# A change to a kernel

A Trainium2 kernel in Tile for eight cores. Each change is traced through the code before it is run; then its result is given, and at the end why.

## The inputs

From the reference program:

~~~python
kernel_name = 'mk_hybrid_d1_jaxref_r8_004daf'
~~~

The reference program's inputs, by name, type and shape, before any split over the cores:

~~~text
L0_attn_a_x: bfloat16 [4, 1024, 256]
L0_attn_a_w_qkv: bfloat16 [256, 768]
L0_attn_a_w_out: bfloat16 [256, 256]
L0_attn_a_ln_scale: bfloat16 [16]
L0_attn_a_ln_bias: bfloat16 [16]
L0_attn_b_delta: bfloat16 [256, 16, 1]
L0_attn_b_alpha: bfloat16 [256, 16, 1]
L0_attn_b_beta: bfloat16 [256, 16, 1]
L0_attn_b_gamma: bfloat16 [256, 16]
L0_ffn_gate_w: bfloat16 [16, 256]
L0_ffn_w1: bfloat16 [16, 352, 256]
L0_ffn_w2: bfloat16 [16, 256, 176]
L0_ffn_shared_w1: bfloat16 [704, 256]
L0_ffn_shared_w2: bfloat16 [256, 352]
~~~

## The kernel

This version passes the check below.

~~~python
import ml_dtypes
import numpy as np
import concourse.bass as bass
import concourse.tile as tile
from concourse import mybir
F32 = mybir.dt.float32
BF16 = mybir.dt.bfloat16
ACT = mybir.ActivationFunctionType
ALU = mybir.AluOpType
AX = mybir.AxisListType
GROUPS = [list(range(8))]
EPS = 1e-5
def input_shard_spec():
    return {}
def _tables():
    i = np.arange(128)
    ident = np.eye(128)
    same = (i[:, None] // 16) == (i[None, :] // 16)
    cen = ident - same / 16.0
    blk = same / 16.0
    hsel = ((i[:, None] // 16) == np.arange(8)[None, :]) / 16.0
    rep = (i[:, None] == (i[None, :] % 16)).astype(np.float64)
    even = ((i // 16) % 2 == 0).astype(np.float64)[:, None]
    tri = (i[None, :] >= i[:, None]).astype(np.float64)
    small = np.concatenate([ident, cen, blk, rep, even, 1 - even, hsel, tri], axis=1)
    inv = 1.0 / 10000.0 ** (np.arange(0, 16, 2, dtype=np.float32) / np.float32(16))
    ang = np.arange(1024, dtype=np.float32)[None, :] * inv[i % 8][:, None].astype(np.float32)
    sign = np.where((i % 16) < 8, -1.0, 1.0)[:, None]
    rope = np.concatenate([np.cos(ang), np.sin(ang) * sign], axis=1)
    return small.astype(ml_dtypes.bfloat16), rope.astype(ml_dtypes.bfloat16)
def kernel(tc: tile.TileContext, ins: dict, outs: list) -> None:
    nc = tc.nc
    x_in = ins["L0_attn_a_x"]
    wqkv = ins["L0_attn_a_w_qkv"]
    wout_in = ins["L0_attn_a_w_out"]
    out = outs[0]
    small_np, rope_np = _tables()
    small_d = nc.inline_tensor(small_np, name="tbl_small")
    rope_d = nc.inline_tensor(rope_np, name="tbl_rope")
    pid = nc.sync.partition_id()
    bat = pid % 4
    hf = pid // 4
    from contextlib import ExitStack
    with ExitStack() as st:
        cst = st.enter_context(tc.tile_pool(name="cst", bufs=1))
        wk = st.enter_context(tc.tile_pool(name="wk", bufs=2))
        pl = st.enter_context(tc.tile_pool(name="pl", bufs=4))
        ps = st.enter_context(tc.tile_pool(name="ps", bufs=1, space=bass.MemoryType.PSUM))
        dr = st.enter_context(tc.tile_pool(name="dr", bufs=1, space=bass.MemoryType.DRAM))
        def psum(tag, shape, dt=F32):
            return ps.tile(shape, dt, tag=tag, bufs={"s": 2, "f": 1, "o": 2}[tag], name="ps_" + tag)
        NOSYNC = mybir.DependencyInfo(mybir.DependencyClass.NoSync, mybir.DependencyReason.DATA)
        def behind(inst, earlier):
            tc.add_manual_dep(inst.ins, earlier.ins.name, NOSYNC, reason="issue order")
            return inst
        last = {}
        xb = cst.tile([128, 8, 256], BF16, name="xb")
        xv = x_in.rearrange("b (t p) d -> b p t d", p=128)
        for h in range(2):
            nc.sync.dma_start(
                out=xb[:, 4 * h : 4 * h + 4, :],
                in_=xv[bass.ds(bat, 1), :, 4 * h : 4 * h + 4, :].rearrange("o p t d -> (o p) t d"),
            )
            if h == 0:
                wsl = cst.tile([128, 2, 3, 128], BF16, name="wsl")
                wv = wqkv.rearrange("(k p) (s f c) -> f k p s c", p=128, s=3, f=2)
                for k in range(2):
                    nc.sync.dma_start(
                        out=wsl[:, k, :, :],
                        in_=wv[bass.ds(hf, 1), k, :, :, :].rearrange("o p s c -> (o p) s c"),
                    )
        small = cst.tile([128, 650], BF16, name="small")
        nc.scalar.dma_start(out=small[:], in_=small_d[:, :])
        rope = cst.tile([128, 2, 1024], BF16, name="rope")
        rv_ = rope_d[:, :].rearrange("p (s n) -> p s n", s=2)
        for c in range(2):
            nc.scalar.dma_start(out=rope[:, :, 512 * c : 512 * c + 512], in_=rv_[:, :, 512 * c : 512 * c + 512])
        ident, cen, blk, rep = (small[:, 128 * j : 128 * j + 128] for j in range(4))
        hsel = small[:, 514:522]
        tri = small[:, 522:650]
        lnp = cst.tile([128, 2], BF16, name="lnp")
        nc.vector.memset(lnp[:], 0.0)
        nc.gpsimd.dma_start(out=lnp[0:16, 0:1], in_=ins["L0_attn_a_ln_scale"][:].unsqueeze(1))
        nc.gpsimd.dma_start(out=lnp[0:16, 1:2], in_=ins["L0_attn_a_ln_bias"][:].unsqueeze(1))
        epst = cst.tile([128, 1], F32, name="epst")
        nc.vector.memset(epst[:], EPS)
        mhalf = cst.tile([128, 2], F32, name="mhalf")
        nc.vector.memset(mhalf[:], -0.5)
        nc.scalar.preload_act_table(ACT.Sqrt)
        w1 = ins["L0_ffn_w1"].rearrange("e o h -> (e o) h")
        w1T = cst.tile([128, 2, 5632], BF16, name="w1T")
        sw1T = cst.tile([128, 2, 704], BF16, name="sw1T")
        gwT = cst.tile([128, 2, 16], BF16, name="gwT")
        w2f = wk.tile([128, 16, 2, 176], BF16, name="w2f", tag="wide", bufs=2)
        w2n = wk.tile([128, 2, 22, 128], BF16, name="w2n", tag="wide", bufs=2)
        w2T = cst.tile([128, 22, 256], BF16, name="w2T")
        sw2f = cst.tile([128, 2, 384], BF16, name="sw2f")
        sw2T = cst.tile([128, 3, 256], BF16, name="sw2T")
        w1R = cst.tile([128, 2, 2, 6, 128], BF16, name="w1R")
        wout = cst.tile([128, 2, 256], BF16, name="wout")
        xres = cst.tile([128, 2, 2, 256], BF16, name="xres")
        dab = cst.tile([128, 2, 4, 16], BF16, name="dab")
        def load_weights():
            nc.gpsimd.memset(sw2f[:, :, 352:384], 0.0)
            nc.sync.dma_start_transpose(out=gwT[:], in_=ins["L0_ffn_gate_w"][:, :])
            nc.sync.dma_start_transpose(out=sw1T[:], in_=ins["L0_ffn_shared_w1"][:, :])
            nc.sync.dma_start(out=w2f[:], in_=ins["L0_ffn_w2"].rearrange("e (p k) i -> p e k i", k=2))
            nc.sync.dma_start(
                out=sw2f[:, :, 0:352], in_=ins["L0_ffn_shared_w2"].rearrange("(p k) i -> p k i", k=2)
            )
            for q in range(4):
                nc.sync.dma_start_transpose(
                    out=w1T[:, :, 1408 * q : 1408 * q + 1408], in_=w1[1408 * q : 1408 * q + 1408, :]
                )
            for k in range(2):
                nc.gpsimd.tensor_copy(out=w2n[:, k, 0:16, :], in_=w2f[:, :, k, 0:128])
                for kk in range(2):
                    nc.gpsimd.tensor_copy(
                        out=w2n[:, k, 16 + 3 * kk : 19 + 3 * kk, :].rearrange("p s (e j) -> p s e j", e=8),
                        in_=w2f[:, 8 * kk : 8 * kk + 8, k, 128:176].rearrange("p e (s j) -> p s e j", s=3),
                    )
            for k in range(2):
                nc.sync.dma_start_transpose(
                    out=sw2T[:, :, 128 * k : 128 * k + 128], in_=sw2f[:, k, :]
                )
                nc.sync.dma_start_transpose(
                    out=w2T[:, :, 128 * k : 128 * k + 128],
                    in_=w2n[:, k, :, :].rearrange("p t c -> p (t c)"),
                )
            for a in range(2):
                for tt in range(2):
                    for bb in range(2):
                        nc.sync.dma_start(
                            out=xres[64 * bb : 64 * bb + 64, a, tt, :],
                            in_=x_in[2 * tt + bb, bass.ds(pid * 64 + 512 * a, 64), :],
                        )
            nc.sync.dma_start(out=wout[:], in_=wout_in.rearrange("(k p) e -> p k e", p=128))
            for j, nm in enumerate(("delta", "alpha", "beta")):
                nc.sync.dma_start(
                    out=dab[:, :, j, :], in_=ins["L0_attn_b_" + nm].rearrange("(k p) n o -> p k (n o)", p=128)
                )
            nc.sync.dma_start(
                out=dab[:, :, 3, :], in_=ins["L0_attn_b_gamma"].rearrange("(k p) n -> p k n", p=128)
            )
        def load_weights2():
            w1Tv = w1T[:].rearrange("p k (e o) -> p k e o", e=16)
            for k in range(2):
                for g in range(2):
                    for kk in range(2):
                        o = 176 * g + 128
                        behind(nc.gpsimd.tensor_copy(
                            out=w1R[:, k, g, 3 * kk : 3 * kk + 3, :].rearrange("p s (e j) -> p s e j", e=8),
                            in_=w1Tv[:, k, 8 * kk : 8 * kk + 8, o : o + 48].rearrange("p e (s j) -> p s e j", s=3),
                        ), last["sq1"])
        def transposes_done():
            for d, src in (
                (0, w1T[:, 0, 0:5632:1408]), (4, w2T[:, 21, 0:256:128]), (6, sw2T[:, 2, 0:256:128]),
                (8, sw1T[:, 0, 0:1]), (9, gwT[:, 0, 0:1]),
            ):
                n = src.shape[1]
                behind(nc.gpsimd.tensor_copy(out=recv[0][:, 0, d : d + n], in_=src), last["sq0"])
        dg = cst.tile([128, 4, 2, 128], BF16, name="dg")
        def conv_kernel():
            sg2 = cst.tile([128, 2, 2, 16], F32, name="sg2")
            behind(nc.scalar.activation(out=sg2[:], in_=dab[:, :, 0:2, :], func=ACT.Tanh, scale=0.5), last["sil"])
            nc.gpsimd.tensor_scalar(out=sg2[:], in0=sg2[:], scalar1=0.5, scalar2=0.5, op0=ALU.mult, op1=ALU.add)
            pp = cst.tile([128, 2, 16], F32, name="pp")
            qq = cst.tile([128, 2, 16], F32, name="qq")
            ww = cst.tile([128, 4, 2, 16], F32, name="ww")
            nc.gpsimd.tensor_mul(out=pp[:], in0=sg2[:, :, 0, :], in1=sg2[:, :, 1, :])
            nc.gpsimd.tensor_scalar(out=qq[:], in0=pp[:], scalar1=-1.0, scalar2=1.0, op0=ALU.mult, op1=ALU.add)
            nc.gpsimd.tensor_mul(out=pp[:], in0=pp[:], in1=dab[:, :, 2, :])
            nc.gpsimd.tensor_mul(out=pp[:], in0=pp[:], in1=dab[:, :, 3, :])
            nc.gpsimd.tensor_scalar(out=ww[:, 0], in0=pp[:], scalar1=0.25, scalar2=None, op0=ALU.mult)
            for s in range(1, 4):
                nc.gpsimd.tensor_mul(out=ww[:, s], in0=ww[:, s - 1], in1=qq[:])
            kc = cst.tile([128, 4, 2], F32, name="kc")
            nc.vector.reduce_sum(out=kc[:], in_=ww[:], axis=AX.X)
            for s in range(4):
                for k in range(2):
                    nc.vector.tensor_scalar(
                        out=dg[:, s, k, :], in0=ident, scalar1=kc[:, s, k : k + 1], scalar2=None, op0=ALU.mult
                    )
        wsw = cst.tile([128, 2, 2, 128], BF16, name="wsw")
        gb = cst.tile([128, 2], F32, name="gb")
        ceng = cst.tile([128, 128], BF16, name="ceng")
        xn = xb
        evod = cst.tile([128, 2], F32, name="evod")
        nc.vector.tensor_copy(out=evod[:], in_=small[:, 512:514])
        xnT = cst.tile([128, 2, 1024], BF16, name="xnT")
        kT = cst.tile([128, 1024], BF16, name="kT")
        qT = cst.tile([128, 2, 1024], BF16, name="qT")
        vv = cst.tile([128, 8, 8, 17], BF16, name="vv")
        def prep_small():
            for k in range(2):
                sv = wsl[:, k, 0:2, :].rearrange("p s (h t j) -> p (s h) t j", t=2, j=8)
                dv = wsw[:, k, :, :].rearrange("p s (h t j) -> p (s h) t j", t=2, j=8)
                for t in range(2):
                    nc.gpsimd.tensor_copy(out=dv[:, :, t, :], in_=sv[:, :, 1 - t, :])
            warm = cst.tile([128, 512], BF16, name="warm")
            nc.vector.memset(warm[:], 0.0)
            wp = psum("f", [128, 512])
            for _ in range(18):
                nc.tensor.matmul(wp[:], lhsT=warm[:, 0:128], rhs=warm[:], start=True, stop=True)
            lnb = cst.tile([128, 128], BF16, name="lnb")
            nc.gpsimd.tensor_copy(out=lnb[:], in_=lnp[:, 0:1].to_broadcast([128, 128]))
            gbp = psum("o", [128, 130])
            nc.tensor.matmul(gbp[:, 0:128], lhsT=lnb[:], rhs=rep, start=True, stop=True)
            nc.tensor.matmul(gbp[:, 128:130], lhsT=rep, rhs=lnp[:], start=True, stop=True)
            nc.scalar.copy(out=gb[:], in_=gbp[:, 128:130])
            nc.vector.tensor_mul(out=ceng[:], in0=gbp[:, 0:128], in1=cen)
        wrk = [cst.tile([128, 4, 8], F32, name=f"wrk{c}") for c in range(2)]
        qf, sq, pcs, pgs, t12s = {}, {}, {}, {}, {}
        def ln_in(c):
            mv = cst.tile([128, 4, 2], F32, name=f"mvA{c}")
            sd = cst.tile([128, 4], F32, name=f"sdA{c}")
            for t in range(4):
                bs = pl.tile([128, 6], F32, name="bs")
                st_ = nc.vector.bn_stats(out=bs[:], in_=xb[:, 4 * c + t, :])
                if c == 1:
                    behind(st_, last["xnT0"])
                nc.vector.bn_aggr(out=mv[:, t, :], in_=bs[:])
            nc.scalar.activation(out=sd[:], in_=mv[:, :, 1], func=ACT.Sqrt, bias=epst[:])
            nc.vector.reciprocal(out=sd[:], in_=sd[:])
            if c == 1:
                nm = cst.tile([128, 4], F32, name="nmA")
                nc.vector.scalar_tensor_tensor(
                    out=nm[:], in0=mv[:, :, 0], scalar=-1.0, in1=sd[:], op0=ALU.mult, op1=ALU.mult
                )
            for t in range(4):
                xt_ = xb[:, 4 * c + t, :]
                if c == 0:
                    nc.vector.tensor_scalar(
                        out=xt_, in0=xt_, scalar1=mv[:, t, 0:1], scalar2=sd[:, t : t + 1],
                        op0=ALU.subtract, op1=ALU.mult,
                    )
                else:
                    nc.scalar.activation(
                        out=xt_, in_=xt_, func=ACT.Identity, scale=sd[:, t : t + 1], bias=nm[:, t : t + 1]
                    )
        def tr_in(c):
            pt = psum("o", [128, 2, 512], BF16)
            for k in range(2):
                for t in range(4):
                    nc.tensor.transpose(
                        pt[:, k, 128 * t : 128 * t + 128], xn[:, 4 * c + t, 128 * k : 128 * k + 128], ident
                    )
            nc.scalar.copy(out=xnT[:, 0, 512 * c : 512 * c + 512], in_=pt[:, 0])
            last[f"xnT{c}"] = nc.vector.tensor_copy(out=xnT[:, 1, 512 * c : 512 * c + 512], in_=pt[:, 1])
        def proj(c, s):
            cs = slice(512 * c, 512 * c + 512)
            pab = psum("s", [128, 2, 512])
            for w, W in enumerate((wsl, wsw)):
                for k in range(2):
                    nc.tensor.matmul(pab[:, w, :], lhsT=W[:, k, s, :], rhs=xnT[:, k, cs], start=k == 0, stop=k == 1)
            t12 = wk.tile([128, 2, 512], BF16, name="t12")
            nc.vector.tensor_mul(out=t12[:], in0=pab[:], in1=rope[:, :, cs])
            t12s[c, s] = t12
        def center(c, s, part):
            t12 = t12s[c, s]
            if part == 0:
                if s == 1:
                    pcg = psum("f", [128, 2, 512])
                    pcs[c, s], pgs[c, s] = pcg[:, 0, :], pcg[:, 1, :]
                else:
                    pcs[c, s], pgs[c, s] = psum("o", [128, 512])[:], psum("o", [128, 512])[:]
            o_, m_ = (pcs[c, s], cen) if part == 0 else (pgs[c, s], ceng[:])
            nc.tensor.matmul(o_, lhsT=m_, rhs=t12[:, 0], start=True, stop=False)
            nc.tensor.matmul(o_, lhsT=m_, rhs=t12[:, 1], start=False, stop=True)
            if part == 0:
                sq[c, s] = wk.tile([128, 512], BF16, name="sq")
                nc.scalar.activation(out=sq[c, s][:], in_=o_, func=ACT.Square)
        def scale_qk(c, s):
            cs = slice(512 * c, 512 * c + 512)
            pc, q_ = pcs[c, s], sq[c, s]
            nc.tensor.matmul(pc, lhsT=blk, rhs=q_[:], start=True, stop=True)
            if s == 1:
                hs = psum("s", [128, 32])
                for t in range(4):
                    nc.tensor.matmul(
                        hs[:, 8 * t : 8 * t + 8], lhsT=q_[:, 128 * t : 128 * t + 128], rhs=hsel, start=True, stop=True
                    )
            sig = wk.tile([128, 512], F32, name="sig")
            last[f"sqrt{c}"] = nc.scalar.activation(out=sig[:], in_=pc, func=ACT.Sqrt, bias=epst[:])
            if s == 1:
                dst = kT[:, cs]
            else:
                qfull = wk.tile([128, 512], BF16, name="qf")
                dst = qfull[:]
            nc.vector.scalar_tensor_tensor(
                out=dst, in0=sig[:], scalar=gb[:, 1:2], in1=pgs[c, s], op0=ALU.mult, op1=ALU.add
            )
            if s == 1:
                wf = wrk[c][:].rearrange("p t h -> p (t h)")
                nc.vector.tensor_scalar(out=wf, in0=hs[:], scalar1=EPS, scalar2=None, op0=ALU.add)
                nc.vector.tensor_mul(out=wf, in0=wf, in1=wf)
                nc.vector.reciprocal(out=wf, in_=wf)
            if s == 0:
                for g in range(2):
                    nc.vector.tensor_scalar(
                        out=qT[:, g, cs], in0=dst, scalar1=evod[:, g : g + 1], scalar2=None, op0=ALU.mult
                    )
        def values(c):
            pv = psum("f", [128, 4, 8, 16])
            for t in range(4):
                for k in range(2):
                    nc.tensor.matmul(
                        pv[:, t].rearrange("p h d -> p (h d)"),
                        lhsT=xnT[:, k, 512 * c + 128 * t : 512 * c + 128 * t + 128],
                        rhs=wsl[:, k, 2, :], start=k == 0, stop=k == 1,
                    )
            for t in range(4):
                nc.vector.tensor_mul(
                    out=vv[:, 4 * c + t, :, 0:16], in0=pv[:, t],
                    in1=wrk[c][:, t, :].unsqueeze(2).to_broadcast([128, 8, 16]),
                )
            nc.gpsimd.tensor_copy(out=vv[:, 4 * c : 4 * c + 4, :, 16], in_=wrk[c][:])
        def phase_a():
            ln_in(0)
            tr_in(0)
            proj(0, 1)
            proj(0, 0)
            ln_in(1)
            center(0, 1, 0)
            center(0, 1, 1)
            tr_in(1)
            scale_qk(0, 1)
            center(0, 0, 0)
            center(0, 0, 1)
            proj(1, 1)
            scale_qk(0, 0)
            proj(1, 0)
            center(1, 1, 0)
            center(1, 1, 1)
            center(1, 0, 0)
            scale_qk(1, 1)
            center(1, 0, 1)
            scale_qk(1, 0)
        recv = [cst.tile([128, 8, 64], BF16, name=f"recv{a}") for a in range(2)]
        aosrc = [cst.tile([128, 512], BF16, name=f"aosrc{a}") for a in range(2)]
        recvF = [cst.tile([128, 8, 512], BF16, name="recvF")] * 2
        fsrc = [cst.tile([128, 2, 256], BF16, name=f"fsrc{a}") for a in range(2)]
        def attention():
            ao, av = {}, {}
            pend, late = [], []
            def flush(p):
                P, a, G, m, qs = p
                if (a, G) not in av:
                    av[a, G] = psum("o", [128, 4, 4, 17])
                acc = av[a, G]
                for j in range(qs // 128, 4):
                    for r in range(4):
                        nc.tensor.matmul(
                            acc[:, j, r, :],
                            lhsT=P[:, r, 128 * j - qs : 128 * j - qs + 128],
                            rhs=vv[:, m, 2 * r + G, :],
                            start=(m == 0 and j == 0 and r == 0), stop=(m == 4 * a + 3), skip_group_check=True,
                        )
                if m == 4 * a + 3:
                    with tc.high_priority():
                        if G == 0:
                            ao[a] = wk.tile([128, 4, 8, 16], BF16, name="ao")
                        rd = wk.tile([128, 4, 4, 1], F32, name="rd")
                        nc.vector.reciprocal(out=rd[:], in_=acc[:, :, :, 16:17])
                        nc.vector.tensor_mul(
                            out=ao[a][:].rearrange("p j (r g) d -> p j r g d", g=2)[:, :, :, G, :],
                            in0=acc[:, :, :, 0:16], in1=rd[:].to_broadcast([128, 4, 4, 16]),
                        )
                    if G == 1:
                        late.append(a)
            def finish(a):
                with tc.high_priority():
                    pt = psum("o", [128, 512], BF16)
                    for j in range(4):
                        nc.tensor.transpose(
                            pt[:, 128 * j : 128 * j + 128], ao[a][:, j, :, :].rearrange("p h d -> p (h d)"), ident
                        )
                    nc.scalar.copy(out=aosrc[a][:], in_=pt[:])
                    alltoall(a)
            for a in range(2):
                for G in range(2):
                    for m in range(4 * a + 4):
                        qs = max(0, 128 * m - 512 * a)
                        N = 512 - qs
                        P = wk.tile([128, 4, 512], BF16, name="P", bufs=4)
                        sqb = wk.tile([128, 4, 512], BF16, name="sqb", bufs=3)
                        for h in range(2):
                            sc = psum("s", [128, 2, 512])
                            for i in range(2):
                                r = 2 * h + i
                                nc.tensor.matmul(
                                    sc[:, i, 0:N],
                                    lhsT=kT[32 * r : 32 * r + 32, 128 * m : 128 * m + 128],
                                    rhs=qT[32 * r : 32 * r + 32, G, 512 * a + qs : 512 * a + 512],
                                    start=True, stop=True,
                                )
                            nc.scalar.activation(
                                out=sqb[:, 2 * h : 2 * h + 2, 0:N], in_=sc[:, :, 0:N], func=ACT.Square
                            )
                        nc.vector.tensor_mul(out=P[:, 0:3, 0:N], in0=sqb[:, 0:3, 0:N], in1=sqb[:, 0:3, 0:N])
                        last[f"sq{a}"] = nc.gpsimd.tensor_mul(
                            out=P[:, 3, 0:N], in0=sqb[:, 3, 0:N], in1=sqb[:, 3, 0:N]
                        )
                        if m >= 4 * a:
                            nc.vector.tensor_mul(
                                out=P[:, 0:3, 0:128], in0=P[:, 0:3, 0:128],
                                in1=tri.unsqueeze(1).to_broadcast([128, 3, 128]),
                            )
                            last[f"sq{a}"] = nc.gpsimd.affine_select(
                                out=P[:, 3, 0:128], in_=P[:, 3, 0:128], pattern=[[1, 128]],
                                compare_op=ALU.is_ge, fill=0.0, base=0, channel_multiplier=-1,
                            )
                        if late:
                            finish(late.pop(0))
                        pend.append((P, a, G, m, qs))
                        if len(pend) > 3:
                            flush(pend.pop(0))
                        yield
            while pend:
                flush(pend.pop(0))
                yield
            finish(late.pop(0))
        def alltoall(a, between=lambda: None):
            with tc.collective(replica_groups=GROUPS, shared_outs=[recv[a][:]], sems=1) as cc:
                (sem,) = cc.sems
                inc = cc.remote_dma_broadcast_einops(
                    recv[a][:], aosrc[a][:], remote_sem=sem, rearrange="R p (S i) -> S p R i"
                )
                between()
                cc.wait_inc(sem, inc, acquire=[recv[a][:]])
        xt = [[cst.tile([128, 2, 256], F32, name=f"x{n}_{a}") for n in range(3)] for a in range(2)]
        def layernorm2(src, dst):
            mv = wk.tile([128, 2, 2], F32, name="mv")
            rs = wk.tile([128, 2], F32, name="rs")
            for t in range(2):
                bs = pl.tile([128, 6], F32, name="bs")
                nc.vector.bn_stats(out=bs[:], in_=src[:, t, :])
                nc.vector.bn_aggr(out=mv[:, t, :], in_=bs[:])
            nc.vector.tensor_scalar(out=rs[:], in0=mv[:, :, 1], scalar1=EPS, scalar2=None, op0=ALU.add)
            nc.gpsimd.tensor_tensor(out=rs[:], in0=rs[:], in1=mhalf[:], op=ALU.pow)
            for t in range(2):
                nc.vector.tensor_scalar(
                    out=dst[:, t, :], in0=src[:, t, :], scalar1=mv[:, t, 0:1], scalar2=rs[:, t : t + 1],
                    op0=ALU.subtract, op1=ALU.mult,
                )
        def transpose_tokens(xnn, dst, tag):
            pt = psum(tag, [128, 2, 2, 128], BF16)
            for tt in range(2):
                for k in range(2):
                    nc.tensor.transpose(pt[:, k, tt, :], xnn[:, tt, 128 * k : 128 * k + 128], ident)
            nc.scalar.copy(out=dst, in_=pt[:].rearrange("p k t c -> p k (t c)"))
        def outproj(a, tag):
            rv = recv[a][:].rearrange("p (h b) i -> p h (b i)", h=2)
            po = psum(tag, [128, 2, 256])
            for tt in range(2):
                for k in range(2):
                    nc.tensor.matmul(
                        po[:, tt, :], lhsT=rv[:, k, 128 * tt : 128 * tt + 128], rhs=wout[:, k, :],
                        start=k == 0, stop=k == 1,
                    )
            nc.vector.tensor_add(out=xt[a][0][:], in0=po[:], in1=xres[:, a])
        def ffn_prep(a, n, x, tag, res):
            xnn = wk.tile([128, 2, 256], BF16, name="xnn")
            layernorm2(x, xnn)
            xT = wk.tile([128, 2, 256], BF16, name="xT")
            yield
            transpose_tokens(xnn, xT[:], tag)
            res.append(xT)
            yield
            lg = psum(tag, [128, 2, 16])
            for tt in range(2):
                for k in range(2):
                    nc.tensor.matmul(
                        lg[:, tt, :], lhsT=xT[:, k, 128 * tt : 128 * tt + 128], rhs=gwT[:, k, :],
                        start=k == 0, stop=k == 1,
                    )
            cw = wk.tile([128, 2, 16], BF16, name="cw")
            l = wk.tile([128, 2, 16], F32, name="l")
            d = wk.tile([128, 2, 16], F32, name="d")
            m8 = wk.tile([128, 2, 8], F32, name="m8")
            th = wk.tile([128, 2, 16], F32, name="th")
            den = wk.tile([128, 2, 16], F32, name="den")
            ex = wk.tile([128, 2, 16], F32, name="ex")
            tot = wk.tile([128, 2, 1], F32, name="tot")
            nc.vector.tensor_copy(out=l[:], in_=lg[:])
            for tt in range(2):
                nc.vector.max(out=m8[:, tt, :], in_=l[:, tt, :])
            nc.vector.tensor_sub(out=d[:], in0=l[:], in1=m8[:, :, 0:1].to_broadcast([128, 2, 16]))
            nc.scalar.activation(out=th[:], in_=d[:], func=ACT.Tanh, scale=0.5)
            nc.vector.tensor_scalar(out=den[:], in0=th[:], scalar1=-1.0, scalar2=1.0, op0=ALU.mult, op1=ALU.add)
            nc.vector.reciprocal(out=den[:], in_=den[:])
            nc.vector.scalar_tensor_tensor(
                out=ex[:], in0=th[:], scalar=1.0, in1=den[:], op0=ALU.add, op1=ALU.mult
            )
            nc.vector.reduce_sum(out=tot[:], in_=ex[:], axis=AX.X)
            nc.vector.reciprocal(out=tot[:], in_=tot[:])
            nc.vector.tensor_tensor(
                out=d[:], in0=l[:], in1=m8[:, :, 5:6].to_broadcast([128, 2, 16]), op=ALU.is_ge
            )
            nc.vector.tensor_mul(out=ex[:], in0=ex[:], in1=d[:])
            nc.vector.tensor_mul(out=cw[:], in0=ex[:], in1=tot[:].to_broadcast([128, 2, 16]))
            yield
            pt = psum(tag, [16, 2, 128], BF16)
            for tt in range(2):
                nc.tensor.transpose(pt[:, tt, :], cw[:, tt, :], ident)
            ct = wk.tile([16, 256], BF16, name="ct")
            nc.scalar.copy(out=ct[:], in_=pt[:].rearrange("p t c -> p (t c)"))
            ctd = dr.tile([16, 256], BF16, name=f"ctd{a}{n}")
            nc.sync.dma_start(out=ctd[:], in_=ct[:])
            cbm = wk.tile([128, 16, 256], BF16, name="cbm", tag="wide", bufs=2)
            for q in range(2):
                nc.sync.dma_start(
                    out=cbm[:, 8 * q : 8 * q + 8, :],
                    in_=ctd[8 * q : 8 * q + 8, :].rearrange("e t -> (e t)").partition_broadcast(128).rearrange("p (e t) -> p e t", e=8),
                )
            cbr = wk.tile([128, 2, 256], BF16, name="cbr")
            for e8 in range(8):
                nc.sync.dma_start(
                    out=cbr[16 * e8 : 16 * e8 + 16, :, :],
                    in_=ctd[:].rearrange("(k e) t -> e k t", k=2)[e8, :, :].partition_broadcast(16),
                )
            res += [cbm, cbr]
            yield
        PAIRS = [[("s", 0), ("s", 1)]] + [[("m", 2 * e), ("m", 2 * e + 1)] for e in range(8)]
        PAIRS += [[("r", 2 * k), ("r", 2 * k + 1)] for k in range(3)] + [[("s", 2)]]
        def ffn(a, prep, x, dst, tags, hold, alt=False):
            xT = prep[0]
            oacc = psum("o", [128, 2, 256])
            pend = []
            left = [26]
            def down(p):
                pair, ac, _ = p
                for i, (kind, k) in enumerate(pair):
                    R = 96 if (kind, k) == ("s", 2) else 128
                    w2 = sw2T[0:R, k, :] if kind == "s" else w2T[:, k if kind == "m" else 16 + k, :]
                    for tt in range(2):
                        nc.tensor.matmul(
                            oacc[:, tt, :], lhsT=ac[0:R, i, 128 * tt : 128 * tt + 128], rhs=w2,
                            start=(left[0] == 26 and tt == 0), stop=(left[0] == 2), skip_group_check=True,
                        )
                    left[0] -= 1
            todo = []
            def combine(pair, ac, idx):
                eng = nc.gpsimd if alt and idx % 3 == 2 else nc.vector
                cbm, cbr = prep[1:]
                kind, k = pair[0]
                if kind == "m":
                    cb = cbm[:, k : k + 2, :]
                elif k == 2:
                    cb = cbr[:]
                else:
                    cb = cbr[:, k // 3 : k // 3 + 1, :].to_broadcast([128, 2, 256])
                cm = eng.tensor_mul(out=ac[:], in0=ac[:], in1=cb)
                if eng is nc.vector:
                    behind(cm, last["up"])
            for idx, pair in enumerate(PAIRS):
                n = len(pair)
                R = 96 if n == 1 else 128
                tags.append(tags.pop(0))
                gu = psum(tags[-1], [128, 2, 2, 256])
                for i, (kind, k) in enumerate(pair):
                    for g in range(2):
                        for kk in range(2):
                            if kind == "s":
                                w = sw1T[:, kk, 352 * g + 128 * k : 352 * g + 128 * k + R]
                            elif kind == "m":
                                w = w1T[:, kk, 352 * k + 176 * g : 352 * k + 176 * g + 128]
                            else:
                                w = w1R[:, kk, g, k, :]
                            nc.tensor.matmul(
                                gu[0:R, i, g, :], lhsT=w, rhs=xT[:, kk, :], start=kk == 0, stop=kk == 1
                            )
                sg = wk.tile([128, 2, 256], BF16, name="sg", bufs=3)
                last["sil"] = nc.scalar.activation(out=sg[0:R, 0:n], in_=gu[0:R, 0:n, 0, :], func=ACT.Silu)
                ac = wk.tile([128, 2, 256], BF16, name="ac", bufs=11)
                last["up"] = nc.vector.tensor_mul(out=ac[0:R, 0:n], in0=gu[0:R, 0:n, 1, :], in1=sg[0:R, 0:n])
                kind, k = pair[0]
                pend.append((pair, ac, idx))
                if pair[0][0] != "s":
                    todo.append((pair, ac, idx))
                if idx >= hold:
                    while todo:
                        combine(*todo.pop(0))
                for _ in range(2):
                    if pend and idx - pend[0][2] >= 2 and (pend[0][0][0][0] == "s" or idx >= hold):
                        down(pend.pop(0))
                yield
            while pend:
                down(pend.pop(0))
                yield
            def hp(v):
                return v.rearrange("p t (c k) -> p t k c", k=2)
            nc.vector.tensor_add(
                out=hp(dst), in0=oacc[:].rearrange("p t (k c) -> p t k c", k=2), in1=hp(x)
            )
        def conv(a, x, dst, tag):
            xnn = wk.tile([128, 2, 256], BF16, name="xnn")
            layernorm2(x, xnn)
            xp = wk.tile([128, 2, 448], BF16, name="xp")
            nc.gpsimd.memset(xp[:, :, 0:192], 0.0)
            yield
            transpose_tokens(xnn, xp[:, :, 192:448], tag)
            yield
            for tt in range(2):
                pc = psum(tag, [128, 256])
                smax = 2 * tt + 1
                for k in range(2):
                    for s in range(smax + 1):
                        o = (2 * tt - s + 3) * 64
                        nc.tensor.matmul(
                            pc[:, 128 * k : 128 * k + 128], lhsT=xp[:, k, o : o + 128], rhs=dg[:, s, k, :],
                            start=s == 0, stop=s == smax,
                        )
                sl = wk.tile([128, 256], F32, name="sl")
                nc.scalar.activation(out=sl[:], in_=pc[:], func=ACT.Silu)
                nc.vector.tensor_add(out=dst[:, tt, :], in0=sl[:], in1=x[:, tt, :])
        def gather(a):
            with tc.collective(replica_groups=GROUPS, shared_outs=[recvF[a][:]], sems=1) as cc:
                (sem,) = cc.sems
                inc = cc.remote_dma_broadcast_einops(
                    recvF[a][:], fsrc[a][:].rearrange("p t d -> p (t d)"), remote_sem=sem, repeat="R p c -> S p R c"
                )
                cc.wait_inc(sem, inc, acquire=[recvF[a][:]])
            rv = recvF[a][:].rearrange("p r (t d) -> p r t d", t=2)
            for bb in range(2):
                for tt in range(2):
                    nc.sync.dma_start(
                        out=out[2 * tt + bb, 512 * a : 512 * a + 512, :].rearrange("(r i) d -> i r d", i=64),
                        in_=rv[64 * bb : 64 * bb + 64, :, tt, :],
                    )
        def run(gen, n=None):
            k = 0
            while n is None or k < n:
                if next(gen, "end") == "end":
                    return False
                k += 1
            return True
        def prep_stage(a, n, tag, res):
            if n == 0:
                with tc.high_priority():
                    outproj(a, tag)
                gens = [ffn_prep(a, n, xt[a][0][:], tag, res)]
            else:
                gens = [conv(a, xt[a][1][:], xt[a][2][:], tag), ffn_prep(a, n, xt[a][2][:], tag, res)]
            for g in gens:
                more = True
                while more:
                    with tc.high_priority():
                        more = next(g, "end") != "end"
                    if more:
                        yield
        def weave(main, side, gaps):
            for g in gaps:
                run(main, g)
                run(side, 1)
        PEQ = {mybir.EngineType.PE}
        load_weights()
        with tc.manual_schedule(engines=PEQ):
            prep_small()
            phase_a()
            at = attention()
            run(at, 1)
            values(0)
            run(at, 1)
            values(1)
            run(at, 6)
            transposes_done()
            run(at, 6)
            r10, r11, r20, r21 = [], [], [], []
            p10 = prep_stage(0, 0, "f", r10)
            weave(at, p10, (1, 2, 1))
            tg = ["f"]
            f10 = ffn(0, r10, xt[0][0][:], xt[0][1][:], tg, 6)
            for _ in range(3):
                run(f10, 1)
                run(at, 1)
            run(p10)
            run(f10, 1)
            run(at, 1)
            load_weights2()
            run(f10, 1)
            run(at, 2)
            while run(at, 1):
                run(f10, 1)
            tg[:] = ["s", "f", "s"]
            p11 = prep_stage(1, 0, "o", r11)
            weave(f10, p11, (3, 3))
            conv_kernel()
            run(f10)
            f11 = ffn(1, r11, xt[1][0][:], xt[1][1][:], ["s", "f", "s"], 9, True)
            weave(f11, p11, (1,))
            p20 = prep_stage(0, 1, "o", r20)
            weave(f11, p20, (0, 2, 1))
            weave(f11, p11, (1,))
            weave(f11, p20, (3, 1, 4))
            run(f11)
            f20 = ffn(0, r20, xt[0][2][:], fsrc[0][:], ["s", "f", "s"], 5)
            run(p20)
            p21 = prep_stage(1, 1, "o", r21)
            weave(f20, p21, (0, 3, 1, 4, 1, 4))
            run(p21)
            run(f20)
            with tc.high_priority():
                gather(0)
            run(ffn(1, r21, xt[1][2][:], fsrc[1][:], ["s", "f", "s"], 5))
            gather(1)
~~~

## The check

Each version is built for the chip and then run in the instruction-level simulator with its race detector on. The run must end, and the outputs must be finite and agree with the reference within bounds. A version can fail by a data race, a semaphore race, a deadlock, NaN or inf, wrong values, a read of memory that it has not written, or a refusal by the build. The simulator fills memory that was never written with NaN and refuses most reads of bytes that still belong to an earlier tile. Tile gives a tile its slot at its first write; tiles of one tag take their slots in the order in which the code first writes them, while other ready work may be reordered; a deadlock over slots is found when the kernel is built.

## Change 1, to the kernel above

~~~diff
--- before.py
+++ after.py
@@ -178,7 +178,7 @@
             nc.vector.reduce_sum(out=kc[:], in_=ww[:], axis=AX.X)
             for s in range(4):
                 for k in range(2):
-                    nc.vector.tensor_scalar(
+                    nc.gpsimd.tensor_scalar(
                         out=dg[:, s, k, :], in0=ident, scalar1=kc[:, s, k : k + 1], scalar2=None, op0=ALU.mult
                     )
         wsw = cst.tile([128, 2, 2, 128], BF16, name="wsw")
@@ -222,22 +222,12 @@
                 nc.vector.bn_aggr(out=mv[:, t, :], in_=bs[:])
             nc.scalar.activation(out=sd[:], in_=mv[:, :, 1], func=ACT.Sqrt, bias=epst[:])
             nc.vector.reciprocal(out=sd[:], in_=sd[:])
-            if c == 1:
-                nm = cst.tile([128, 4], F32, name="nmA")
-                nc.vector.scalar_tensor_tensor(
-                    out=nm[:], in0=mv[:, :, 0], scalar=-1.0, in1=sd[:], op0=ALU.mult, op1=ALU.mult
-                )
             for t in range(4):
                 xt_ = xb[:, 4 * c + t, :]
-                if c == 0:
-                    nc.vector.tensor_scalar(
-                        out=xt_, in0=xt_, scalar1=mv[:, t, 0:1], scalar2=sd[:, t : t + 1],
-                        op0=ALU.subtract, op1=ALU.mult,
-                    )
-                else:
-                    nc.scalar.activation(
-                        out=xt_, in_=xt_, func=ACT.Identity, scale=sd[:, t : t + 1], bias=nm[:, t : t + 1]
-                    )
+                nc.vector.tensor_scalar(
+                    out=xt_, in0=xt_, scalar1=mv[:, t, 0:1], scalar2=sd[:, t : t + 1],
+                    op0=ALU.subtract, op1=ALU.mult,
+                )
         def tr_in(c):
             pt = psum("o", [128, 2, 512], BF16)
             for k in range(2):
@@ -309,13 +299,12 @@
                         lhsT=xnT[:, k, 512 * c + 128 * t : 512 * c + 128 * t + 128],
                         rhs=wsl[:, k, 2, :], start=k == 0, stop=k == 1,
                     )
-            for t in range(4):
-                nc.vector.tensor_mul(
-                    out=vv[:, 4 * c + t, :, 0:16], in0=pv[:, t],
-                    in1=wrk[c][:, t, :].unsqueeze(2).to_broadcast([128, 8, 16]),
-                )
+            nc.vector.tensor_mul(
+                out=vv[:, 4 * c : 4 * c + 4, :, 0:16], in0=pv[:],
+                in1=wrk[c][:].unsqueeze(3).to_broadcast([128, 4, 8, 16]),
+            )
             nc.gpsimd.tensor_copy(out=vv[:, 4 * c : 4 * c + 4, :, 16], in_=wrk[c][:])
-        def phase_a():
+        def phase_a0():
             ln_in(0)
             tr_in(0)
             proj(0, 1)
@@ -323,19 +312,26 @@
             ln_in(1)
             center(0, 1, 0)
             center(0, 1, 1)
+            center(0, 0, 0)
+            scale_qk(0, 1)
+            center(0, 0, 1)
+            scale_qk(0, 0)
             tr_in(1)
-            scale_qk(0, 1)
-            center(0, 0, 0)
-            center(0, 0, 1)
             proj(1, 1)
-            scale_qk(0, 0)
+        def phase_a1():
+            values(0)
             proj(1, 0)
+            yield
             center(1, 1, 0)
             center(1, 1, 1)
+            yield
             center(1, 0, 0)
             scale_qk(1, 1)
             center(1, 0, 1)
+            yield
             scale_qk(1, 0)
+            values(1)
+            yield
         recv = [cst.tile([128, 8, 64], BF16, name=f"recv{a}") for a in range(2)]
         aosrc = [cst.tile([128, 512], BF16, name=f"aosrc{a}") for a in range(2)]
         recvF = [cst.tile([128, 8, 512], BF16, name="recvF")] * 2
@@ -429,6 +425,26 @@
                 between()
                 cc.wait_inc(sem, inc, acquire=[recv[a][:]])
         xt = [[cst.tile([128, 2, 256], F32, name=f"x{n}_{a}") for n in range(3)] for a in range(2)]
+        I32 = mybir.dt.int32
+        def rsqrt(y, var):
+            v = wk.tile([128, 2], F32, name="rv")
+            z = wk.tile([128, 2], F32, name="rz")
+            nc.vector.tensor_scalar(out=v[:], in0=var, scalar1=EPS, scalar2=None, op0=ALU.add)
+            nc.vector.tensor_scalar(
+                out=z[:].bitcast(I32), in0=v[:].bitcast(I32), scalar1=1, scalar2=None, op0=ALU.logical_shift_right
+            )
+            nc.vector.tensor_scalar(
+                out=y[:].bitcast(I32), in0=z[:].bitcast(I32), scalar1=-1.0, scalar2=1597463007.0,
+                op0=ALU.mult, op1=ALU.add,
+            )
+            for _ in range(3):
+                nc.vector.tensor_mul(out=z[:], in0=y[:], in1=y[:])
+                nc.vector.scalar_tensor_tensor(
+                    out=z[:], in0=z[:], scalar=-0.5, in1=v[:], op0=ALU.mult, op1=ALU.mult
+                )
+                nc.vector.scalar_tensor_tensor(
+                    out=y[:], in0=z[:], scalar=1.5, in1=y[:], op0=ALU.add, op1=ALU.mult
+                )
         def layernorm2(src, dst):
             mv = wk.tile([128, 2, 2], F32, name="mv")
             rs = wk.tile([128, 2], F32, name="rs")
@@ -436,8 +452,7 @@
                 bs = pl.tile([128, 6], F32, name="bs")
                 nc.vector.bn_stats(out=bs[:], in_=src[:, t, :])
                 nc.vector.bn_aggr(out=mv[:, t, :], in_=bs[:])
-            nc.vector.tensor_scalar(out=rs[:], in0=mv[:, :, 1], scalar1=EPS, scalar2=None, op0=ALU.add)
-            nc.gpsimd.tensor_tensor(out=rs[:], in0=rs[:], in1=mhalf[:], op=ALU.pow)
+            rsqrt(rs, mv[:, :, 1])
             for t in range(2):
                 nc.vector.tensor_scalar(
                     out=dst[:, t, :], in0=src[:, t, :], scalar1=mv[:, t, 0:1], scalar2=rs[:, t : t + 1],
@@ -539,9 +554,9 @@
                             start=(left[0] == 26 and tt == 0), stop=(left[0] == 2), skip_group_check=True,
                         )
                     left[0] -= 1
-            todo = []
+            todo, done_at, flip = [], {}, iter(range(99))
             def combine(pair, ac, idx):
-                eng = nc.gpsimd if alt and idx % 3 == 2 else nc.vector
+                eng = nc.vector if alt and next(flip) % 2 else nc.gpsimd
                 cbm, cbr = prep[1:]
                 kind, k = pair[0]
                 if kind == "m":
@@ -576,15 +591,19 @@
                 last["up"] = nc.vector.tensor_mul(out=ac[0:R, 0:n], in0=gu[0:R, 0:n, 1, :], in1=sg[0:R, 0:n])
                 kind, k = pair[0]
                 pend.append((pair, ac, idx))
+                done_at[idx] = idx + 1
                 if pair[0][0] != "s":
                     todo.append((pair, ac, idx))
-                if idx >= hold:
-                    while todo:
+                    done_at[idx] = 99
+                for _ in range(2):
+                    if todo and idx >= hold:
+                        done_at[todo[0][2]] = idx + 1
                         combine(*todo.pop(0))
-                for _ in range(2):
-                    if pend and idx - pend[0][2] >= 2 and (pend[0][0][0][0] == "s" or idx >= hold):
+                    if pend and idx > done_at[pend[0][2]]:
                         down(pend.pop(0))
                 yield
+            while todo:
+                combine(*todo.pop(0))
             while pend:
                 down(pend.pop(0))
                 yield
@@ -657,35 +676,32 @@
         load_weights()
         with tc.manual_schedule(engines=PEQ):
             prep_small()
-            phase_a()
+            phase_a0()
             at = attention()
-            run(at, 1)
-            values(0)
-            run(at, 1)
-            values(1)
-            run(at, 6)
+            a1 = phase_a1()
+            weave(at, a1, (1, 1, 0, 1))
+            run(at, 4)
             transposes_done()
             run(at, 6)
             r10, r11, r20, r21 = [], [], [], []
             p10 = prep_stage(0, 0, "f", r10)
             weave(at, p10, (1, 2, 1))
             tg = ["f"]
-            f10 = ffn(0, r10, xt[0][0][:], xt[0][1][:], tg, 6)
-            for _ in range(3):
-                run(f10, 1)
-                run(at, 1)
+            f10 = ffn(0, r10, xt[0][0][:], xt[0][1][:], tg, 5, True)
+            run(f10, 1)
+            run(at, 2)
+            run(f10, 1)
+            run(at, 1)
             run(p10)
             run(f10, 1)
-            run(at, 1)
-            load_weights2()
-            run(f10, 1)
-            run(at, 2)
+            run(at, 3)
             while run(at, 1):
                 run(f10, 1)
+            load_weights2()
+            conv_kernel()
             tg[:] = ["s", "f", "s"]
             p11 = prep_stage(1, 0, "o", r11)
-            weave(f10, p11, (3, 3))
-            conv_kernel()
+            weave(f10, p11, (2, 3))
             run(f10)
             f11 = ffn(1, r11, xt[1][0][:], xt[1][1][:], ["s", "f", "s"], 9, True)
             weave(f11, p11, (1,))
@@ -694,7 +710,7 @@
             weave(f11, p11, (1,))
             weave(f11, p20, (3, 1, 4))
             run(f11)
-            f20 = ffn(0, r20, xt[0][2][:], fsrc[0][:], ["s", "f", "s"], 5)
+            f20 = ffn(0, r20, xt[0][2][:], fsrc[0][:], ["s", "f", "s"], 5, True)
             run(p20)
             p21 = prep_stage(1, 1, "o", r21)
             weave(f20, p21, (0, 3, 1, 4, 1, 4))
@@ -702,5 +718,5 @@
             run(f20)
             with tc.high_priority():
                 gather(0)
-            run(ffn(1, r21, xt[1][2][:], fsrc[1][:], ["s", "f", "s"], 5))
+            run(ffn(1, r21, xt[1][2][:], fsrc[1][:], ["s", "f", "s"], 5, True))
             gather(1)
~~~

### Trace

1. Hunks in order.
 - `conv_kernel`: the eight `dg` writes move from VectorE to GpSimd.
 - `ln_in(1)`: normalises on VectorE, and `nm` is gone.
 - `values`: one multiply of [128,4,8,16] replaces four.
 - `phase_a` splits into `phase_a0` and the generator `phase_a1`, touching tags s, f, o, t12, sq, sig.
 - `rsqrt` (new tags rv, rz) replaces the GpSimd `pow`.
 - `ffn`: combines alternate engines, with `done_at` gating `down`; tags ac and o.
 - Driver: new interleaving; `load_weights2` and `conv_kernel` move; hold is 5 and alt is True.

2. `dg`: operands are `ident` (SBUF bf16), `kc[:, s, k : k + 1]` (SBUF fp32, one per partition) and `dg` in SBUF. No PSUM is involved, so GpSimd may do it. `kc` is written by `reduce_sum` just before, and Tile orders the two engines. All readers of `dg` are in `conv`, first run by p20, which is traced after `conv_kernel()`.

3. `ln_in(1)`: `mv` and `sd` are written before the loop and `nm` has no other reader. The in-place `xt_` write follows `bn_stats` of the same slice, and `tr_in(1)` reads it later. The arithmetic is that of c == 0. Closed.

4. `values`: does the wide operand fit? `pv` is 4*8*16*4 = 2048 bytes, one bank. Output strides are 136, 17, 1, and 136 = 8*17, so t and h fold into 32 steps of 17. `wrk` folds to 32 with a zero step. Three free dims remain even unfolded. There is one PSUM input, as the Trainium skill's PSUM page allows for VectorE.

5. Slots in `phase_a0`, two for o, two for s, one for f.
 - o: gbp, pt(0), then pc and pg of (0,0), then pt(1).
 - `center(0, 0, 0)` takes pc's slot once gbp has been read by ACT and VectorE; pg takes its slot in `center(0, 0, 1)` after pt(0) was copied out. pt(1) waits for `sig` of (0,0), whose matmul precedes it on PE.
 - f: wp, then pcg(0,1), released by the `kT` write.
 - s: pab(0,1), pab(0,0), hs, pab(1,1); each earlier one has its reader ready.
 - sq: #1 and #2 live together, two slots. t12 #3 reuses #1, whose matmuls came in `center(0, 1, *)`.
 No cycle appears.

6. `weave(at, a1, (1, 1, 0, 1))` by hand.
 - at m=0 reads `kT[0:128]` and `qT[.., 0:512]`, written in `phase_a0`. Then `values(0)` and `proj(1, 0)`; t12 #4 reuses #2, already consumed.
 - at m=1, then `center(1, 1, *)`: f is free once the `vv` multiply has read pv.
 - No attention step, then `center(1, 0, 0)`, `scale_qk(1, 1)`, `center(1, 0, 1)`: o takes pc and pg.
 - at m=2, then `scale_qk(1, 0)` and `values(1)`; f is free after the `kT` write.
 Could an attention accumulator take o between pc and pg? `if len(pend) > 3` first fires at step 4, so no. The four yields match four gaps. Step 4 flushes m=0 with `vv` of `values(0)` present. Step 9 is the first to need the second half of `qT` and `kT`, already written.

7. `transposes_done()` now comes after 7 attention steps, not 8. `last["sq0"]` exists from step 1. `finish(0)` runs when step 11's flush has filled `late`, that is at step 12, so the local `recv[0]` writes still precede the collective that shares `recv[0]`. That dependency still keeps remote writes behind the transposes, the danger the Trainium skill's debugging page gives for crossbar transposes beside remote writes.

8. f10 and attention: 3+4+6+4 = 17 steps, with p10 through its gate. `prep[0]` exists from p10's second yield. Then f10 idx 0, at 18-19, idx 1, at 20, rest of p10, idx 2, at 21-23, then idx 3, 4, 5, 6 beside at 24-27; the next call performs `finish(1)`.
 o at idx 2: step 19 closed (1,0), step 20 opened (1,1), and `oacc` takes the other slot. `finish(1)` needs a slot after the last flush and gets that of (1,1). `prep[1:]` is first used at idx 5, after `run(p10)`.

9. `w1R`: `load_weights2()` is traced with f10 at idx 7 next, and "r" pairs start at idx 9. `last["sq1"]` is set. `conv_kernel` needs `last["sil"]`, set from f10. Both close.

10. Does ac with 11 slots suffice under `done_at`? The worst is f11, hold 9.
 - idx 2 downs pair 0. Through idx 8 nothing more goes.
 - idx 9: combines 1, 2 (done_at 10); front 1 needs idx > 10.
 - idx 10: combines 3, 4; no down, live 1..10.
 - idx 11: live 1..11, exactly 11; combines 5, 6 and downs 1, 2.
 - idx 12: reuses a slot freed on PE before its own matmuls; combines 7, 8 and downs 3, 4.
 - Tail: `while todo` combines 9, 10, 11 before `while pend` downs the rest.
 Pair 12 has done_at 13 and goes in the tail. No uncombined pair is downed: unset ones hold 99. With hold 5, idx 5 combines 1, 2 and idx 7 downs them.

11. Accumulation flags: 25 pieces; `left` starts at 26, and the last piece sees 2, so `stop` lands right. Pair 0 is always first down, so `start` clears the bank once. GpSimd combines read and write only SBUF bf16 (`ac`, `cbm`, `cbr`).

12. Later weaves. p11's cbm comes after f11 idx 4, before idx 9. p20's steps: LN, transpose, conv end with LN, transpose, gate, cbm; the last comes with f11 at idx 12, and its wide slot was cbm of f10, finished. p21 takes the slot of f11's cbm, likewise finished. Beside the held `oacc`, the other o slot serves one prep tile at a time.

13. `rsqrt`. The shift works on raw bits and is exact, by the Trainium skill's raw-bit section. Next, `scalar1=-1.0, scalar2=1597463007.0` runs in fp32: is losing low bits fatal? The values are near 5e8 and 1.6e9; rounding costs at most about a hundred units of 2^23 per binade, a relative error near 1e-5 in the seed. The seed's own 3.4 percent error dominates. Newton: z = y*y, z = -0.5*z*v, y = (z+1.5)*y; the errors go 1.7e-3, about 5e-6, then rounding. The result stays a positive int32. `v` is at least EPS, so no zero arises. `y`, `z`, `v` are each written before reading; the bitcast keeps 4-byte elements. Whether the builder takes an integer immediate for the shift is not printed, but the form is an ordinary one.

14. Space: two tags of 8-byte tiles are added and `nm` goes, so growth is negligible.

15. Weighing: no fault was found. The riskiest new access is the delayed `down` against the 11 ac slots, closed by `if pend and idx > done_at[pend[0][2]]` freeing two at idx 11. Next is the integer seed, closed by `for _ in range(3)`. The forecast is that the version passes.

Verdict before the run: it passes the check (chance of passing: 83 in 100).

### Result

The version passed the check.

## Why change 1 passed

A near version deadlocked:

~~~text
concourse.bass_interp.DeadlockException: Deadlock detected!
Tile ps_o_451 (needed by I-452, InstMatmult from kernel.py::349) is waiting for a slot of tag 'o' of pool 'ps' (bufs=2); all of that tag's slots are held by ps_o_417, ps_o_418.
If the tiles on a line above must be live at the same time, raise bufs= for their tag or give some of them another tag.
Core 0, ins I-453, InstMatmult from kernel.py::349 deadlocked waiting for instruction I-452, InstMatmult from kernel.py::349 to start in instruction I-453
Core 0, ins I-454, InstMatmult from kernel.py::349 deadlocked waiting for instruction I-453, InstMatmult from kernel.py::349 to start in instruction I-454
[cut]
~~~

From that version to this one:

~~~diff
--- before.py
+++ after.py
@@ -680,5 +680,5 @@
             at = attention()
             a1 = phase_a1()
-            weave(at, a1, (1, 1, 1, 1))
+            weave(at, a1, (1, 1, 0, 1))
             run(at, 4)
             transposes_done()
~~~

The tight place is tag "o", which has two slots. In the third part of `phase_a1`, `center(1, 0, 0)` and `center(1, 0, 1)` write the tiles made by `psum("o", [128, 512])[:], psum("o", [128, 512])[:]`. Both stay live until `scale_qk(1, 0)`, in the fourth part, has read them. `flush` makes the attention accumulator, also an "o" tile, under `if len(pend) > 3`, so first at attention step 4.

With `weave(at, a1, (1, 1, 0, 1))`, only 1+1+0+1 = 3 steps precede the fourth part. Step 4 comes in `run(at, 4)`, after `scale_qk(1, 0)`. With (1, 1, 1, 1), step 4 runs before it. The accumulator then needs a third slot, and the PE work that leads to a release stands behind it in the PE order fixed by `tc.manual_schedule(engines=PEQ)`.

The near run's message fits: ps_o_451, needed by a matmul, waits while ps_o_417 and ps_o_418 hold both slots. By the hunk headers, line 349 of `kernel.py` is the matmul in `flush`, so ps_o_451 is the accumulator; the two held tiles, numbered in a row, are pc and pg of (1, 0), the last "o" tiles made before it.

The rule comes from the code and the message: a tile must not need a slot ahead of the work, on the same ordered engine, that frees one. In the kernel before the change, `phase_a()` ended before `attention()` began.

On a chip. No chip run of this version is shown, and a pass in the simulator leaves that open.

The trace in hindsight. The forecast was right. Step 6 decided it: it ran the four gaps and found that `len(pend) > 3` "first fires at step 4", when `scale_qk(1, 0)` has already been issued. Its question asked about "between pc and pg"; the near version broke after both, before `scale_qk(1, 0)`.

Step 6 is false in "Step 9 is the first to need the second half of `qT` and `kT`". Step 9 needs that half of `qT` only; `kT` past column 512 is first read at m = 4 of a = 1, step 13.

Step 15 named the 11 ac slots as riskiest and left out the "o" slots. Step 13 left open whether the builder takes the shift's integer immediate; the pass settles that.

To carry over. When generator steps are interleaved under a fixed PE order, count at each gap which PSUM tiles of a tag are still unread. Check that the step which first writes another tile of that tag comes after the work that frees a slot.
